# A change to a kernel

A Trainium2 kernel in Tile for eight cores. Each change is traced through the code before it is run; then its result is given, and at the end why.

## The inputs

From the reference program:

~~~python
kernel_name = 'mk_recurrent_d1_jaxref_r4_74a9dc'
~~~

The reference program's inputs, by name, type and shape, before any split over the cores:

~~~text
L0_attn_x: bfloat16 [8, 512, 256]
L0_attn_Wq: bfloat16 [256, 256]
L0_attn_bq: bfloat16 [256]
L0_attn_Wdown: bfloat16 [256, 64]
L0_attn_bdown: bfloat16 [64]
L0_attn_Wup: bfloat16 [64, 512]
L0_attn_bup: bfloat16 [512]
L0_attn_Wout: bfloat16 [256, 256]
L0_attn_bout: bfloat16 [256]
L0_ffn_W_qkv: bfloat16 [256, 768]
L0_ffn_b_qkv: bfloat16 [768]
L0_ffn_W_gate: bfloat16 [256, 8]
L0_ffn_b_gate: bfloat16 [8]
L0_ffn_W_experts: bfloat16 [8, 256, 256]
L0_ffn_b_experts: bfloat16 [8, 256]
~~~

## The kernel

This version passes the check below.

~~~python
import ml_dtypes
import numpy as np
import concourse.bass as bass
import concourse.tile as tile
from concourse import mybir
from concourse.libnrt import (
    PhysicalAddress,
    get_dma_mask_from_physical,
    logical_to_physical_core_id,
)
_N_CORES = 8
F32 = mybir.dt.float32
BF16 = mybir.dt.bfloat16
ACTF = mybir.ActivationFunctionType
ALU = mybir.AluOpType
AX = mybir.AxisListType
ENG = mybir.EngineType
T, D, H, HD, E, DL = 512, 256, 16, 16, 8, 64
NT = T // 128
NG = 4
def input_shard_spec():
    return {"L0_attn_x": (("core_a", "core_b", "hbm"), None, None)}
def _view(t, off, dims):
    b = t[:] if not isinstance(t, bass.AP) else t
    return bass.AP(b.tensor, b.offset + off, [b.ap[0], *[list(d) for d in dims]])
def _route(arm):
    base = arm.logical - arm.logical % 8
    phys = lambda r: logical_to_physical_core_id(base + r, arm.node_id_4, trn_type="TRN2")
    dst = phys(0)
    masks = [get_dma_mask_from_physical(phys(r), dst) for r in range(8)]
    return arm.logical % 8, masks, PhysicalAddress.from_phys(dst, node_id=arm.node_id_4)
def kernel(tc: tile.TileContext, ins: dict, outs: list) -> None:
    nc = tc.nc
    ins = {k: v[tuple(slice(None) for _ in v.shape)] for k, v in ins.items()}
    x_in = ins["L0_attn_x"][0]
    out = outs[0][:, :, :]
    ident_d = nc.inline_tensor(np.eye(128, dtype=np.float32).astype(ml_dtypes.bfloat16), name="ident_c")
    ind_d = nc.inline_tensor(np.repeat(np.eye(8, dtype=np.float32), 16, axis=0).astype(ml_dtypes.bfloat16), name="ind_c")
    with (
        tc.tile_pool(name="const", bufs=1) as cp,
        tc.tile_pool(name="work", bufs=2) as wp,
        tc.tile_pool(name="pp", bufs=4) as pp,
        tc.tile_pool(name="dram", bufs=1, space=bass.MemoryType.DRAM) as dp,
    ):
        recv = cp.tile([128, 8, NT, D], BF16, name="recv")
        with tc.collective(
            replica_groups=[list(range(8))], shared_outs=[recv[:]], sems=NT + 1
        ) as cc:
            with tc.manual_schedule(engines={ENG.PE, ENG.SP}):
                _body(tc, nc, ins, x_in, out, ident_d, ind_d, cp, wp, pp, dp, recv, cc)
def _body(tc, nc, ins, x_in, out, ident_d, ind_d, cp, wp, pp, dp, recv, cc):
    scpool = [tc.tile_pool(name=f"sc{i}", bufs=1, space=bass.MemoryType.PSUM, reuse_waits="tile") for i in range(2)]
    scps = [scpool[0].__enter__()]
    pa = tc.tile_pool(name="pa", bufs=5, space=bass.MemoryType.PSUM)
    mp = pa.__enter__()
    x_sb = cp.tile([128, NT, D], BF16, name="x_sb")
    xv = x_in.rearrange("(t p) d -> p t d", p=128)
    nc.sync.dma_start(out=x_sb[:, 0:2, :], in_=xv[:, 0:2, :])
    nc.scalar.dma_start(out=x_sb[:, 2:4, :], in_=xv[:, 2:4, :])
    ident = cp.tile([128, 128], BF16, name="ident")
    nc.sync.dma_start(out=ident[:], in_=ident_d[:, :])
    wqkv = cp.tile([128, 2, 3 * D], BF16, name="wqkv")
    wqv = ins["L0_ffn_W_qkv"].rearrange("(k p) c -> p k c", p=128)
    nc.sync.dma_start(out=wqkv[:, 0, :], in_=wqv[:, 0, :])
    nc.scalar.dma_start(out=wqkv[:, 1, :], in_=wqv[:, 1, :])
    bqkv = cp.tile([1, 3 * D], BF16, name="bqkv")
    nc.scalar.dma_start(out=bqkv[:], in_=ins["L0_ffn_b_qkv"].unsqueeze(0))
    wg = cp.tile([128, 2, E], BF16, name="wg")
    nc.sync.dma_start(out=wg[:], in_=ins["L0_ffn_W_gate"].rearrange("(k p) c -> p k c", p=128))
    bg = cp.tile([128, E], BF16, name="bg")
    nc.sync.dma_start(out=bg[:], in_=ins["L0_ffn_b_gate"].unsqueeze(0).broadcast_to([128, E]))
    wdn = cp.tile([128, 2, DL], BF16, name="wdn")
    nc.sync.dma_start(out=wdn[:], in_=ins["L0_attn_Wdown"].rearrange("(k p) c -> p k c", p=128))
    bdn = cp.tile([1, DL], BF16, name="bdn")
    nc.sync.dma_start(out=bdn[:], in_=ins["L0_attn_bdown"].unsqueeze(0))
    wup = cp.tile([128, 2 * D], BF16, name="wup")
    nc.gpsimd.memset(wup[:], 0.0)
    nc.sync.dma_start(out=wup[0:DL, :], in_=ins["L0_attn_Wup"][:, :])
    nc.sync.dma_start(out=wup[DL:DL + 1, :], in_=ins["L0_attn_bup"].unsqueeze(0))
    wq = cp.tile([128, 2, D], BF16, name="wq")
    nc.sync.dma_start(out=wq[:], in_=ins["L0_attn_Wq"].rearrange("(k p) c -> p k c", p=128))
    bqb = cp.tile([128, D], BF16, name="bqb")
    nc.sync.dma_start(out=bqb[:], in_=ins["L0_attn_bq"].unsqueeze(0).broadcast_to([128, D]))
    we = cp.tile([128, 2, E, D], BF16, name="we")
    for k in range(2):
        nc.sync.dma_start(
            out=we[:, k, :, :],
            in_=ins["L0_ffn_W_experts"][:, k * 128:(k + 1) * 128, :].rearrange("e p f -> p e f"),
        )
    be = cp.tile([128, D], BF16, name="be")
    nc.gpsimd.memset(be[:], 0.0)
    nc.sync.dma_start(out=be[0:E, :], in_=ins["L0_ffn_b_experts"][:, :])
    nc.sync.dma_start(out=be[32:33, :], in_=ins["L0_ffn_b_qkv"][2 * D:3 * D].unsqueeze(0))
    wo = cp.tile([128, 2, D], BF16, name="wo")
    nc.sync.dma_start(out=wo[:], in_=ins["L0_attn_Wout"].rearrange("(k p) c -> p k c", p=128))
    bo = cp.tile([128, D], BF16, name="bo")
    nc.sync.dma_start(out=bo[:], in_=ins["L0_attn_bout"].unsqueeze(0).broadcast_to([128, D]))
    ones = cp.tile([1, 1], BF16, name="ones")
    nc.vector.memset(ones[:], 1.0)
    eps = cp.tile([128, 1], F32, name="eps")
    nc.vector.memset(eps[:], 1e-5)
    kbd = [cp.tile([128, T // 16, 128], BF16, name=f"kbd{i}") for i in range(2)]
    vbd = [cp.tile([128, T // 16, 128], BF16, name=f"vbd{i}") for i in range(2)]
    warm = cp.tile([128, 512], BF16, name="warm")
    nc.vector.memset(warm[:], 0.0)
    nc.vector.memset(kbd[0][:], 0.0)
    ind = cp.tile([128, 8], BF16, name="ind")
    nc.gpsimd.dma_start(out=ind[:], in_=ind_d[:, :])
    latT = cp.tile([128, T], BF16, name="latT")
    nc.gpsimd.memset(latT[DL:128, :], 0.0)
    nc.gpsimd.memset(latT[DL:DL + 1, :], 1.0)
    vF = cp.tile([128, NT, H, HD + 1], BF16, name="vF")
    nc.gpsimd.memset(vF[:, :, :, HD:HD + 1], 1.0)
    cT = cp.tile([128, T], BF16, name="cT")
    nc.gpsimd.memset(cT[:], 0.0)
    nc.gpsimd.memset(cT[32:33, :], 1.0)
    io = cp.tile([128, E], F32, name="io")
    for e in range(E):
        nc.gpsimd.memset(io[:, e:e + 1], float(e))
    for z in (vbd[0], kbd[1], vbd[1]):
        nc.gpsimd.memset(z[:], 0.0)
    wps = mp.tile([128, 512], F32, name="wps", tag="b")
    for _ in range(10):
        nc.tensor.matmul(wps[:], lhsT=warm[:, 0:128], rhs=warm[:], start=True, stop=True)
    st = cp.tile([128, NT, 6], F32, name="st")
    mv = cp.tile([128, NT, 2], F32, name="mv")
    sd = cp.tile([128, NT], F32, name="sd")
    rstd = cp.tile([128, NT], F32, name="rstd")
    xn = cp.tile([128, NT, D], BF16, name="xn")
    xnT = cp.tile([128, 2, T], BF16, name="xnT")
    nc.scalar.activation(out=sd[:, 0:1], in_=eps[:], func=ACTF.Sqrt)
    for hf in range(2):
        h2 = slice(2 * hf, 2 * hf + 2)
        for t in (2 * hf, 2 * hf + 1):
            nc.vector.bn_stats(out=st[:, t, :], in_=x_sb[:, t, :])
            nc.vector.bn_aggr(out=mv[:, t, :], in_=st[:, t, :])
        nc.scalar.activation(out=sd[:, h2], in_=mv[:, h2, 1], func=ACTF.Sqrt, bias=eps[:, 0:1])
    edum = cp.tile([128, 1], F32, name="edum")
    nc.scalar.activation(out=edum[:], in_=sd[:, 3:4], func=ACTF.Exp, scale=0.0)
    def ln(hf):
        h2 = slice(2 * hf, 2 * hf + 2)
        nc.vector.reciprocal(out=rstd[:, h2], in_=sd[:, h2])
        pt = mp.tile([128, 2, 512], BF16, name="pt", tag="b")
        for t in (2 * hf, 2 * hf + 1):
            nc.vector.tensor_scalar(
                out=xn[:, t, :], in0=x_sb[:, t, :], scalar1=mv[:, t, 0:1], scalar2=rstd[:, t:t + 1],
                op0=ALU.subtract, op1=ALU.mult,
            )
            for k in range(2):
                nc.tensor.transpose(
                    out=pt[:, k, (t % 2) * 128:(t % 2 + 1) * 128], in_=xn[:, t, k * 128:(k + 1) * 128],
                    identity=ident[:]
                )
        nc.vector.tensor_copy(out=xnT[:, :, hf * 256:hf * 256 + 256], in_=pt[:, :, 0:256])
    def head(g, j):
        o, b = divmod(g, 2)
        return 8 * b + 2 * j + o
    bF = cp.tile([128, 4], F32, name="bF")
    bd = cp.tile([DL, 1], F32, name="bd")
    def biases():
        pbq = mp.tile([128, 512], F32, name="pbq", tag="b")
        for b in range(2):
            for i in range(2):
                nc.tensor.matmul(pbq[:, 2 * b + i:2 * b + i + 1],
                                 lhsT=bqkv[0:1, i * D + 128 * b:i * D + 128 * b + 128], rhs=ones[0:1, 0:1],
                                 start=True, stop=True)
        nc.tensor.matmul(pbq[0:DL, 8:9], lhsT=bdn[0:1, :], rhs=ones[0:1, 0:1], start=True, stop=True)
        nc.vector.tensor_copy(out=bF[:], in_=pbq[:, 0:4])
        nc.vector.tensor_copy(out=bd[:], in_=pbq[0:DL, 8:9])
    qkF = [cp.tile([128, 2, T], BF16, name=f"qkF{g}") for g in range(NG)]
    def projF(b, lo, hi):
        cs = slice(lo, hi)
        for i in range(2):
            ps = mp.tile([128, 512], F32, name="ps", tag="b")
            for k in range(2):
                nc.tensor.matmul(ps[:, 0:hi - lo], lhsT=wqkv[:, k, i * D + 128 * b:i * D + 128 * b + 128],
                                 rhs=xnT[:, k, cs], start=(k == 0), stop=(k == 1))
            bias = bF[:, 2 * b + i:2 * b + i + 1]
            if i == 1:
                nc.scalar.activation(out=qkF[b][:, i, cs], in_=ps[:, 0:hi - lo], func=ACTF.Identity, bias=bias)
            else:
                nc.vector.tensor_scalar(out=qkF[b][:, i, cs], in0=ps[:, 0:hi - lo], scalar1=bias, scalar2=None,
                                        op0=ALU.add)
    def shift(b):
        nc.sync.dma_start(out=qkF[2 + b][0:112, :, :], in_=qkF[b][16:128, :, :])
    def projVF(t2):
        ps = mp.tile([128, 512], F32, name="ps", tag="b")
        for t in (2 * t2, 2 * t2 + 1):
            for k in range(2):
                nc.tensor.matmul(
                    ps[:, (t % 2) * D:(t % 2 + 1) * D], lhsT=xnT[:, k, t * 128:(t + 1) * 128],
                    rhs=wqkv[:, k, 2 * D:3 * D], start=(k == 0), stop=(k == 1),
                )
        nc.vector.tensor_copy(
            out=vF[:, 2 * t2:2 * t2 + 2, :, 0:HD], in_=ps[:].rearrange("p (t h d) -> p t h d", t=2, h=H)
        )
    moe_sb = cp.tile([128, NT, D], F32, name="moe_sb")
    s_sb = cp.tile([128, NT, D], F32, name="s_sb")
    acc = {}
    def scores(us, sc):
        for kt in range(NT):
            for i, (c, g, j) in enumerate(us):
                r = slice(32 * j, 32 * j + 16)
                nc.tensor.matmul(
                    sc[:, i, kt * 128:(kt + 1) * 128], lhsT=qkF[g][r, 1, kt * 128:(kt + 1) * 128],
                    rhs=qkF[g][r, 0, c * 128:(c + 1) * 128], start=True, stop=True,
                )
    def pvmul(us, p):
        for i, (c, g, j) in enumerate(us):
            if c not in acc:
                acc[c] = [accp.tile([128, H, HD + 1], F32, name="accF", tag="acc"), 0]
            a = acc[c][0]
            h = head(g, j)
            for kt in range(NT):
                nc.tensor.matmul(a[:, h, :], lhsT=p[:, i, kt * 128:(kt + 1) * 128], rhs=vF[:, kt, h, :],
                                 start=(kt == 0), stop=(kt == NT - 1))
            acc[c][1] += 1
            if c < NT - 1:
                if acc[c][1] == H:
                    fin1(c, 0, H)
            elif acc[c][1] == H // 2:
                fin1(c, 0, H // 2)
                fin2(c, 0, H // 2)
                store(c, 0, H // 2)
            elif acc[c][1] == H:
                fin1(c, H // 2, H)
                fin2(c, H // 2, H)
                store(c, H // 2, H)
    zs = [cp.tile([128, D], F32, name=f"z{c}") for c in range(NT)]
    ys = [cp.tile([128, D], BF16, name=f"y{c}") for c in range(NT)]
    def fin1(c, h0, h1):
        with tc.high_priority():
            a = acc[c][0]
            n = h1 - h0
            rec = wp.tile([128, H], F32, name="recF")
            nc.vector.reciprocal(out=rec[:, 0:n], in_=a[:, h0:h1, HD])
            nc.vector.tensor_tensor(
                out=zs[c][:, h0 * HD:h1 * HD].rearrange("p (h d) -> p h d", h=n), in0=a[:, h0:h1, 0:HD],
                in1=rec[:, 0:n].unsqueeze(2).broadcast_to([128, n, HD]), op=ALU.mult,
            )
    def fin2(c, h0=0, h1=H):
        cs = slice(h0 * HD, h1 * HD)
        n = (h1 - h0) * HD
        z, y = zs[c][:, cs], ys[c][:, cs]
        nc.vector.tensor_tensor(out=z, in0=z, in1=moe_sb[:, c, cs], op=ALU.add)
        th = wp.tile([128, D], F32, name="th")
        nc.scalar.activation(out=th[:, 0:n], in_=z, func=ACTF.Tanh, scale=0.5)
        u = wp.tile([128, D], F32, name="u")
        nc.vector.tensor_tensor(out=u[:, 0:n], in0=z, in1=s_sb[:, c, cs], op=ALU.mult)
        w = wp.tile([128, D], F32, name="w")
        nc.vector.scalar_tensor_tensor(out=w[:, 0:n], in0=th[:, 0:n], scalar=1.0, in1=u[:, 0:n], op0=ALU.add, op1=ALU.mult)
        nc.vector.tensor_tensor(out=y, in0=w[:, 0:n], in1=x_sb[:, c, cs], op=ALU.add)
        send(c, cs)
    def sem_of(c, cs):
        return cc.sems[c + (cs.start > 0)]
    def send(c, cs):
        for arm in tc.SwitchCoreId([ENG.Pool]):
            rank, masks, dst = _route(arm)
            cc.remote_dma(
                recv[:, rank, c, cs], ys[c][:, cs], remote_sem=sem_of(c, cs), pid=dst.pnc, routing_id=dst.rid,
                dma_engine_mask=masks[rank],
            )
    def store(c, h0=0, h1=H):
        cs = slice(h0 * HD, h1 * HD)
        ov = out.rearrange("r (c p) d -> c p r d", p=128)
        for arm in tc.SwitchCoreId([ENG.Pool, ENG.SP]):
            rank, masks, dst = _route(arm)
            if rank == 0:
                cc.wait_inc(sem_of(c, cs), sum(m.bit_count() for m in masks), acquire=[recv[:, :, c, cs]])
                nc.sync.dma_start(out=ov[c][:, :, cs], in_=recv[:, :, c, cs])
    NB = T // 8
    bo2 = cp.tile([128, D], F32, name="bo2")
    qd = cp.tile([128, NT, HD, H], BF16, name="qd")
    kd = cp.tile([128, NT, HD, H], BF16, name="kd")
    vn = cp.tile([128, NT, H, HD], BF16, name="vn")
    qD = dp.tile([T, D], BF16, name="qD")
    kD = dp.tile([T, D], BF16, name="kD")
    vD = dp.tile([T, D], BF16, name="vD")
    oD = dp.tile([T, D], BF16, name="oD")
    dD = dp.tile([T, H], F32, name="dD")
    qx = [cp.tile([128, NB // 2, H], BF16, name=f"qx{i}") for i in range(2)]
    def lat(hf):
        cs = slice(hf * 256, hf * 256 + 256)
        pl = mp.tile([128, 512], F32, name="pl", tag="b")
        for k in range(2):
            nc.tensor.matmul(pl[0:DL, 0:256], lhsT=wdn[:, k, :], rhs=xnT[:, k, cs], start=(k == 0), stop=(k == 1))
        nc.vector.tensor_scalar(out=latT[0:DL, cs], in0=pl[0:DL, 0:256], scalar1=bd[:, 0:1], scalar2=None, op0=ALU.add)
    def L_proj(t):
        ts_ = slice(t * 128, (t + 1) * 128)
        pk = mp.tile([128, 512], F32, name="pk", tag="b")
        nc.tensor.matmul(pk[:], lhsT=latT[:, ts_], rhs=wup[:], start=True, stop=True)
        pkv = pk[:].rearrange("p (g d) -> p g d", g=H)
        nc.scalar.copy(out=kd[:, t, :, :], in_=pkv[:, :, 0:16].rearrange("p g d -> p d g"))
        nc.scalar.copy(out=vn[:, t, :, :], in_=pkv[:, :, 16:32])
        pq = mp.tile([128, 512], F32, name="pq", tag="b")
        for k in range(2):
            nc.tensor.matmul(pq[:, 0:D], lhsT=xnT[:, k, ts_], rhs=wq[:, k, :], start=(k == 0), stop=(k == 1))
        nc.vector.tensor_tensor(
            out=qd[:, t, :, :], in0=pq[:, 0:D].rearrange("p (h d) -> p d h", h=H),
            in1=bqb[:].rearrange("p (h d) -> p d h", h=H), op=ALU.add,
        )
    def L_store(hf):
        rows, tt = slice(hf * 256, hf * 256 + 256), slice(2 * hf, 2 * hf + 2)
        for sb, dr in ((kd, kD), (vn, vD), (qd, qD)):
            nc.sync.dma_start(out=dr[rows, :].rearrange("(t p) c -> p t c", p=128),
                              in_=sb[:, tt, :, :].rearrange("p t a b -> p t (a b)"))
    def L_load(hf):
        rows = slice(hf * 256, hf * 256 + 256)
        for eng, dr, bd_ in ((nc.gpsimd, vD, vbd), (nc.sync, kD, kbd)):
            src = dr[rows, :].rearrange("(n t) (d g) -> t d n g", t=8, d=16)
            for t8 in range(8):
                eng.dma_start(out=bd_[hf][16 * t8:16 * t8 + 16, :, 16 * t8:16 * t8 + 16], in_=src[t8])
        nc.sync.dma_start(out=qx[hf][:], in_=qD[rows, :].rearrange("(n t) (d h) -> (t d) n h", t=8, d=16))
    et, dn = {}, {}
    def L_scores(hf, sc):
        for n in range(NB // 2):
            nc.tensor.matmul(sc[:, 0, n * H:(n + 1) * H], lhsT=kbd[hf][:, n, :], rhs=qx[hf][:, n, :], start=True, stop=True)
    def L_exp(hf, sc):
        et[hf] = wp.tile([128, NB // 2, H], BF16, name="et")
        nc.scalar.activation(out=et[hf][:].rearrange("p n h -> p (n h)"), in_=sc[:, 0, :], func=ACTF.Exp, scale=0.25)
    def L_pv(hf, sc):
        nc.tensor.matmul(sc[0:8, 1, :], lhsT=ind[:], rhs=et[hf][:].rearrange("p n h -> p (n h)"), start=True, stop=True)
        for n in range(NB // 2):
            nc.tensor.matmul(sc[:, 0, n * H:(n + 1) * H], lhsT=vbd[hf][:, n, :], rhs=et[hf][:, n, :], start=True, stop=True)
    def L_ev(hf, sc):
        rows = slice(hf * 256, hf * 256 + 256)
        dS = wp.tile([8, NB // 2, H], F32, name="dS")
        nc.vector.tensor_copy(out=dS[:].rearrange("p n h -> p (n h)"), in_=sc[0:8, 1, :])
        oS = wp.tile([128, NB // 2, H], BF16, name="oS")
        with tc.high_priority():
            nc.vector.tensor_copy(out=oS[:].rearrange("p n h -> p (n h)"), in_=sc[:, 0, :])
        nc.sync.dma_start(out=dD[rows, :].rearrange("(n t) h -> t n h", t=8), in_=dS[:])
        nc.sync.dma_start(out=oD[rows, :].rearrange("(n t) (d h) -> (t d) n h", t=8, d=16), in_=oS[:])
        dt_ = wp.tile([128, 2, H], F32, name="dt")
        nc.sync.dma_start(out=dt_[:], in_=dD[rows, :].rearrange("(t p) h -> p t h", p=128))
        ot = wp.tile([128, 2, HD, H], BF16, name="ot")
        nc.sync.dma_start(out=ot[:].rearrange("p t d h -> p t (d h)"), in_=oD[rows, :].rearrange("(t p) c -> p t c", p=128))
        dn[hf] = [dt_, ot]
    def L_tr(hf):
        dt_, ot = dn[hf]
        rc = wp.tile([128, 2, H], F32, name="rcL")
        nc.vector.reciprocal(out=rc[:], in_=dt_[:])
        o = wp.tile([128, 2, H, HD], BF16, name="oL")
        po = mp.tile([128, 2, 2, 256], BF16, name="po", tag="b")
        for i in range(2):
            nc.vector.tensor_tensor(out=o[:, i, :, :].rearrange("p h d -> p d h"), in0=ot[:, i, :, :],
                                    in1=rc[:, i, :].unsqueeze(1).broadcast_to([128, HD, H]), op=ALU.mult)
            for k in range(2):
                nc.tensor.transpose(out=po[:, i, k, 0:128], in_=_view(o, i * D + k * 128, [[1, 128]]), identity=ident[:])
        oT = wp.tile([128, 2, 2, 128], BF16, name="oT")
        nc.vector.tensor_copy(out=oT[:], in_=po[:, :, :, 0:128])
        dn[hf] = oT
    def L_out(hf):
        oT = dn[hf]
        pso = mp.tile([128, 2, D], F32, name="pso", tag="b")
        for i in range(2):
            for k in range(2):
                nc.tensor.matmul(pso[:, i, :], lhsT=oT[:, i, k, :], rhs=wo[:, k, :], start=(k == 0), stop=(k == 1))
        nc.vector.scalar_tensor_tensor(
            out=s_sb[:, 2 * hf:2 * hf + 2, :], in0=pso[:], scalar=0.5,
            in1=bo2[:].unsqueeze(1).broadcast_to([128, 2, D]), op0=ALU.mult, op1=ALU.add,
        )
    def gating1():
        pg = mp.tile([128, 512], F32, name="pg", tag="b")
        for t in range(NT):
            for k in range(2):
                nc.tensor.matmul(pg[:, t * E:(t + 1) * E], lhsT=xnT[:, k, t * 128:(t + 1) * 128],
                                 rhs=wg[:, k, :], start=(k == 0), stop=(k == 1))
        lg = cp.tile([128, NT, E], F32, name="lg")
        nc.vector.tensor_tensor(
            out=lg[:], in0=pg[:, 0:NT * E].rearrange("p (t e) -> p t e", t=NT),
            in1=bg[:].unsqueeze(1).broadcast_to([128, NT, E]), op=ALU.add,
        )
        m8 = cp.tile([128, NT, E], F32, name="m8")
        i8 = cp.tile([128, NT, E], mybir.dt.uint32, name="i8")
        for t in range(NT):
            nc.vector.max(out=m8[:, t, :], in_=lg[:, t, :])
            nc.vector.max_index(out=i8[:, t, :], in_max=m8[:, t, :], in_values=lg[:, t, :])
        idx = cp.tile([128, NT, 2], F32, name="idx")
        nc.vector.tensor_copy(out=idx[:], in_=i8[:, :, 0:2])
        dl = cp.tile([128, NT, E], F32, name="dl")
        nc.vector.tensor_tensor(out=dl[:], in0=lg[:], in1=m8[:, :, 0:1].broadcast_to([128, NT, E]), op=ALU.subtract)
        eg = cp.tile([128, NT, E], F32, name="eg")
        nc.scalar.activation(out=eg[:], in_=dl[:], func=ACTF.Exp)
        sg = cp.tile([128, NT], F32, name="sg")
        nc.vector.tensor_reduce(out=sg[:], in_=eg[:], axis=AX.X, op=ALU.add)
        rg = cp.tile([128, NT], F32, name="rg")
        nc.vector.reciprocal(out=rg[:], in_=sg[:])
        mk = cp.tile([128, NT, 2, E], F32, name="mk")
        iob = io[:].unsqueeze(1).broadcast_to([128, NT, E])
        for i in range(2):
            nc.vector.tensor_tensor(out=mk[:, :, i, :], in0=iob, in1=idx[:, :, i:i + 1].broadcast_to([128, NT, E]),
                                    op=ALU.is_equal)
        nc.vector.tensor_tensor(out=mk[:, :, 0, :], in0=mk[:, :, 0, :], in1=mk[:, :, 1, :], op=ALU.add)
        nc.vector.tensor_tensor(out=eg[:], in0=eg[:], in1=rg[:].unsqueeze(2).broadcast_to([128, NT, E]), op=ALU.mult)
        cb = cp.tile([128, NT, E], BF16, name="cb")
        nc.vector.tensor_tensor(out=cb[:], in0=eg[:], in1=mk[:, :, 0, :], op=ALU.mult)
        return cb
    def gating2(cb):
        pc = mp.tile([128, 1024], BF16, name="pc", tag="b")
        for t in range(NT):
            nc.tensor.transpose(out=pc[0:E, t * 128:(t + 1) * 128], in_=cb[:, t, :], identity=ident[:])
        nc.vector.tensor_copy(out=cT[0:E, :], in_=pc[0:E, 0:T])
        cd = dp.tile([E, T], BF16, name="cd")
        nc.sync.dma_start(out=cd[:], in_=cT[0:E, :])
        return cT, cd
    def gating3():
        cT, cd = st_moe["c"]
        for hf in range(2):
            cbc = cp.tile([128, E, 256], BF16, name=f"cbc{hf}")
            nc.sync.dma_start(
                out=cbc[:], in_=cd[:, hf * 256:hf * 256 + 256].unsqueeze(0).broadcast_to([128, E, 256])
            )
            st_moe["b", hf] = cbc
            st_moe["xs", hf] = cp.tile([128, E, 2, 256], BF16, name=f"xs{hf}")
    st_moe = {}
    def moe_xs(hf, e0):
        cbc, xs = st_moe["b", hf], st_moe["xs", hf]
        for e in range(e0, e0 + 4):
            nc.vector.tensor_tensor(
                out=xs[:, e, :, :], in0=xnT[:, :, hf * 256:hf * 256 + 256],
                in1=cbc[:, e, :].unsqueeze(1).broadcast_to([128, 2, 256]), op=ALU.mult
            )
    def moe_mm(t, part):
        cT, xs = st_moe["c"][0], st_moe["xs", t // 2]
        ts_ = slice(t * 128, (t + 1) * 128)
        if part == 0:
            st_moe[t] = mp.tile([128, 512], F32, name="pm", tag="b")
            nc.tensor.matmul(st_moe[t][:, 0:D], lhsT=cT[:, ts_], rhs=be[:], start=True, stop=False)
        pm = st_moe[t]
        for e in range(4 * part, 4 * part + 4):
            for k in range(2):
                nc.tensor.matmul(pm[:, 0:D], lhsT=xs[:, e, k, (t % 2) * 128:(t % 2) * 128 + 128], rhs=we[:, k, e, :],
                                 start=False, stop=(e == E - 1 and k == 1))
        if part == 1:
            nc.vector.tensor_copy(out=moe_sb[:, t, :], in_=pm[:, 0:D])
    units = [(c, g, j) for c in range(NT) for g in ((0, 1, 2, 3) if c < NT - 1 else (0, 2, 1, 3)) for j in range(4)]
    groups = [units[0:2]] + [units[i:i + 3] for i in range(2, 62, 3)] + [units[62:64]]
    items = [("F", u) for u in groups]
    for pos, it in ((6, ("A", 0)), (9, ("B", 0)), (11, ("A", 1)), (14, ("B", 1))):
        items.insert(pos, it)
    todo = {}
    def at(i, *fns):
        todo.setdefault(i, []).extend(fns)
    def gate2():
        st_moe["c"] = gating2(cb)
    at(0, lambda: L_store(1))
    at(0, lambda: gating3(), lambda: L_load(1))
    at(0, lambda: nc.gpsimd.tensor_scalar(out=bo2[:], in0=bo[:], scalar1=0.5, scalar2=None, op0=ALU.mult))
    for i in range(4):
        at(1 + i, lambda i=i: moe_xs(i // 2, 4 * (i % 2)))
    at(4, lambda: moe_mm(0, 0))
    at(5, lambda: moe_mm(0, 1))
    at(7, lambda: moe_mm(1, 0))
    at(8, lambda: moe_mm(1, 1))
    at(10, lambda: moe_mm(2, 0))
    at(12, lambda: moe_mm(2, 1))
    at(13, lambda: moe_mm(3, 0))
    at(15, lambda: moe_mm(3, 1))
    at(16, lambda: L_tr(0))
    at(17, lambda: L_out(0), lambda: fin2(0), lambda: fin2(1), lambda: store(0), lambda: store(1))
    at(19, lambda: L_tr(1))
    at(20, lambda: L_out(1))
    at(22, lambda: fin2(2), lambda: store(2))
    n = len(items)
    sct, pt = {}, {}
    def mm(i):
        kind, u = items[i]
        sct[i] = scps[i % 2].tile([128, 3, T], F32, name="scores", tag="sc")
        {"F": scores, "A": L_scores, "B": L_pv}[kind](u, sct[i])
    def act(i):
        kind, u = items[i]
        if kind == "F":
            m = len(u)
            pt[i] = pp.tile([128, 3, T], BF16, name="p")
            nc.scalar.activation(out=pt[i][:, 0:m, :], in_=sct[i][:, 0:m, :], func=ACTF.Exp, scale=0.25)
        else:
            (L_exp if kind == "A" else L_ev)(u, sct[i])
    ln(0)
    ln(1)
    biases()
    projF(0, 0, 256)
    lat(0)
    projF(0, 256, T)
    shift(0)
    cb = gating1()
    lat(1)
    L_proj(0)
    mm(0)
    act(0)
    L_proj(1)
    L_store(0)
    projF(1, 0, T)
    shift(1)
    projVF(0)
    projVF(1)
    L_proj(2)
    L_proj(3)
    gate2()
    L_load(0)
    pa.__exit__(None, None, None)
    scps.append(scpool[1].__enter__())
    with (
        tc.tile_pool(name="acc", bufs=1, space=bass.MemoryType.PSUM, reuse_waits="tile") as accp,
        tc.tile_pool(name="misc", bufs=1, space=bass.MemoryType.PSUM, reuse_waits="tile") as mp,
    ):
        for i in range(n):
            if i:
                act(i)
            if i + 1 < n:
                mm(i + 1)
            for fn in todo.get(i, ()):
                fn()
            if i and items[i - 1][0] == "F":
                pvmul(items[i - 1][1], pt[i - 1])
        pvmul(items[n - 1][1], pt[n - 1])
    for p in reversed(scpool):
        p.__exit__(None, None, None)
~~~

## The check

Each version is built for the chip and then run in the instruction-level simulator with its race detector on. The run must end, and the outputs must be finite and agree with the reference within bounds. A version can fail by a data race, a semaphore race, a deadlock, NaN or inf, wrong values, a read of memory that it has not written, or a refusal by the build. The simulator fills memory that was never written with NaN and refuses most reads of bytes that still belong to an earlier tile. Tile gives a tile its slot at its first write; tiles of one tag take their slots in the order in which the code first writes them, while other ready work may be reordered; a deadlock over slots is found when the kernel is built.

## Change 1, to the kernel above

~~~diff
--- before.py
+++ after.py
@@ -39,7 +39,7 @@
     with (
         tc.tile_pool(name="const", bufs=1) as cp,
         tc.tile_pool(name="work", bufs=2) as wp,
-        tc.tile_pool(name="pp", bufs=4) as pp,
+        tc.tile_pool(name="pp", bufs=5) as pp,
         tc.tile_pool(name="dram", bufs=1, space=bass.MemoryType.DRAM) as dp,
     ):
         recv = cp.tile([128, 8, NT, D], BF16, name="recv")
@@ -208,7 +208,7 @@
     def pvmul(us, p):
         for i, (c, g, j) in enumerate(us):
             if c not in acc:
-                acc[c] = [accp.tile([128, H, HD + 1], F32, name="accF", tag="acc"), 0]
+                acc[c] = [_view(accp.tile([128, 512], F32, name="accF", tag="acc"), 0, [[HD + 1, H], [1, HD + 1]]), 0]
             a = acc[c][0]
             h = head(g, j)
             for kt in range(NT):
@@ -428,39 +428,39 @@
             st_moe[t] = mp.tile([128, 512], F32, name="pm", tag="b")
             nc.tensor.matmul(st_moe[t][:, 0:D], lhsT=cT[:, ts_], rhs=be[:], start=True, stop=False)
         pm = st_moe[t]
-        for e in range(4 * part, 4 * part + 4):
-            for k in range(2):
-                nc.tensor.matmul(pm[:, 0:D], lhsT=xs[:, e, k, (t % 2) * 128:(t % 2) * 128 + 128], rhs=we[:, k, e, :],
-                                 start=False, stop=(e == E - 1 and k == 1))
-        if part == 1:
+        for i in range((0, 5, 11)[part], (5, 11, 16)[part]):
+            e, k = divmod(i, 2)
+            nc.tensor.matmul(pm[:, 0:D], lhsT=xs[:, e, k, (t % 2) * 128:(t % 2) * 128 + 128], rhs=we[:, k, e, :],
+                             start=False, stop=(i == 15))
+        if part == 2:
             nc.vector.tensor_copy(out=moe_sb[:, t, :], in_=pm[:, 0:D])
     units = [(c, g, j) for c in range(NT) for g in ((0, 1, 2, 3) if c < NT - 1 else (0, 2, 1, 3)) for j in range(4)]
     groups = [units[0:2]] + [units[i:i + 3] for i in range(2, 62, 3)] + [units[62:64]]
     items = [("F", u) for u in groups]
-    for pos, it in ((6, ("A", 0)), (9, ("B", 0)), (11, ("A", 1)), (14, ("B", 1))):
+    for pos, it in ((8, ("A", 0)), (10, ("B", 0)), (12, ("A", 1)), (14, ("B", 1))):
         items.insert(pos, it)
     todo = {}
     def at(i, *fns):
         todo.setdefault(i, []).extend(fns)
     def gate2():
         st_moe["c"] = gating2(cb)
-    at(0, lambda: L_store(1))
-    at(0, lambda: gating3(), lambda: L_load(1))
-    at(0, lambda: nc.gpsimd.tensor_scalar(out=bo2[:], in0=bo[:], scalar1=0.5, scalar2=None, op0=ALU.mult))
-    for i in range(4):
-        at(1 + i, lambda i=i: moe_xs(i // 2, 4 * (i % 2)))
-    at(4, lambda: moe_mm(0, 0))
-    at(5, lambda: moe_mm(0, 1))
-    at(7, lambda: moe_mm(1, 0))
-    at(8, lambda: moe_mm(1, 1))
-    at(10, lambda: moe_mm(2, 0))
-    at(12, lambda: moe_mm(2, 1))
-    at(13, lambda: moe_mm(3, 0))
-    at(15, lambda: moe_mm(3, 1))
-    at(16, lambda: L_tr(0))
-    at(17, lambda: L_out(0), lambda: fin2(0), lambda: fin2(1), lambda: store(0), lambda: store(1))
-    at(19, lambda: L_tr(1))
-    at(20, lambda: L_out(1))
+    def keep_warm(k):
+        f = accp.tile([128, 512], F32, name="accF", tag="acc")
+        for _ in range(k):
+            nc.tensor.matmul(f[:], lhsT=warm[:, 0:128], rhs=warm[:], start=True, stop=True)
+    at(0, gate2, lambda: projVF(0), lambda: projVF(1))
+    at(1, lambda: L_proj(2), lambda: L_proj(3), lambda: L_store(1), gating3, lambda: L_load(0), lambda: L_load(1))
+    at(1, lambda: nc.gpsimd.tensor_scalar(out=bo2[:], in0=bo[:], scalar1=0.5, scalar2=None, op0=ALU.mult))
+    at(3, lambda: moe_xs(0, 0), lambda: moe_xs(0, 4))
+    at(4, lambda: moe_xs(1, 0), lambda: moe_xs(1, 4))
+    for t, its in enumerate(((5, 6, 8), (10, 12, 14), (17, 18, 19), (22, 23, 24))):
+        for part, i in enumerate(its):
+            at(i, lambda t=t, part=part: moe_mm(t, part))
+    at(15, lambda: L_tr(0))
+    at(16, lambda: L_out(0))
+    at(17, lambda: fin2(0), lambda: fin2(1), lambda: store(0), lambda: store(1))
+    at(20, lambda: L_tr(1))
+    at(21, lambda: L_out(1))
     at(22, lambda: fin2(2), lambda: store(2))
     n = len(items)
     sct, pt = {}, {}
@@ -482,37 +482,40 @@
     projF(0, 0, 256)
     lat(0)
     projF(0, 256, T)
-    shift(0)
     cb = gating1()
     lat(1)
-    L_proj(0)
     mm(0)
     act(0)
+    shift(0)
+    projF(1, 0, T)
+    L_proj(0)
     L_proj(1)
     L_store(0)
-    projF(1, 0, T)
     shift(1)
-    projVF(0)
-    projVF(1)
-    L_proj(2)
-    L_proj(3)
-    gate2()
-    L_load(0)
     pa.__exit__(None, None, None)
     scps.append(scpool[1].__enter__())
-    with (
-        tc.tile_pool(name="acc", bufs=1, space=bass.MemoryType.PSUM, reuse_waits="tile") as accp,
-        tc.tile_pool(name="misc", bufs=1, space=bass.MemoryType.PSUM, reuse_waits="tile") as mp,
-    ):
-        for i in range(n):
-            if i:
-                act(i)
-            if i + 1 < n:
-                mm(i + 1)
-            for fn in todo.get(i, ()):
-                fn()
-            if i and items[i - 1][0] == "F":
-                pvmul(items[i - 1][1], pt[i - 1])
-        pvmul(items[n - 1][1], pt[n - 1])
-    for p in reversed(scpool):
+    early = tc.tile_pool(name="early", bufs=2, space=bass.MemoryType.PSUM, reuse_waits="tile")
+    mp = early.__enter__()
+    late = []
+    pend = []
+    for i in range(n):
+        if i:
+            act(i)
+        if items[i][0] == "F":
+            pend.append(i)
+        if i == 3:
+            early.__exit__(None, None, None)
+            for nm in ("acc", "misc"):
+                late.append(tc.tile_pool(name=nm, bufs=1, space=bass.MemoryType.PSUM, reuse_waits="tile"))
+            accp, mp = [p.__enter__() for p in late]
+        if i + 1 < n:
+            mm(i + 1)
+        for fn in todo.get(i, ()):
+            fn()
+        if i == 3:
+            keep_warm(3)
+        while i >= 3 and pend and (pend[0] < i or i == n - 1):
+            k = pend.pop(0)
+            pvmul(items[k][1], pt[k])
+    for p in reversed(scpool[:1] + [scpool[1]] + late):
         p.__exit__(None, None, None)
~~~

### Trace

1. Hunks in order.
- `pp` goes from 4 to 5 buffers: 3 KiB more SBUF per partition.
- `acc[c]` becomes a `_view` of a `[128, 512]` F32 tile, tag `acc`: one bank.
- `moe_mm` has three parts, split 0–5, 5–11 and 11–16 of 16 (e, k) pairs. The copy to `moe_sb` moves to `part == 2`.
- The A and B items sit at 8, 10, 12, 14.
- The `todo` table is rewritten. `keep_warm` is new and writes an `accF` tile.
- `gate2`, `projVF`, `L_proj(2)`, `L_proj(3)` and `L_load(0)` move into the loop.
- Pool `early` (2 banks) lives until i == 3, then `acc` and `misc` replace it. `pend` delays `pvmul`.

2. Does PSUM fit? One score tile `[128, 3, 512]` F32 is 6 KiB, three banks. `sc0` 3 + `pa` 5 = 8. After `pa` exits: 3 + 3 + `early` 2 = 8. After `early` exits: 3 + 3 + 1 + 1 = 8. The pools leave in stack order: misc, acc, sc1, sc0. Fits.

3. Is the new acc view legal? `[[HD + 1, H], [1, HD + 1]]` gives 16 heads with step 17, so 272 elements of 512. `a[:, h, :]` and `a[:, h0:h1, HD]` index it as before, inside one bank. The Trainium skill's bank limit of 512 fp32 per matmul holds, also for `keep_warm`. Heads accumulate one after another, so one head's `start` does not break another head's open group. Closed.

4. Does `keep_warm(3)` block the one acc slot? It runs at i = 3 after `late` is entered and before the `while` loop. Its tile is written by three matmuls, `warm` was set by `nc.vector.memset(warm[:], 0.0)`, and nothing reads the tile afterwards. The c = 0 accumulator is first written later on the same in-order PE. No cycle appears.

5. Do five `p` buffers suffice? At i = 3, `pend` is [0, 1, 2, 3], with four tiles live; trips pop 0, 1, 2. At i = 4 `act(4)` takes the fifth slot, then 3 is popped. `act(5)` needs slot 0, freed by `pvmul` of item 0, earlier in program order and depending on nothing later. From then on each trip pops everything below i. At the end, i == n - 1 also pops the last. The 3 KiB growth of `pp` is small.

6. Which item holds which group? Units are 64. Group 0 holds 0–1, group k (1 to 20) holds 3k-1 to 3k+1, and group 21 holds 62–63. With four inserts, n = 26. Groups 0–7 are items 0–7, group 8 is item 9, group 9 item 11, group 10 item 13, and group k ≥ 11 is item k + 4.

7. Do moved early blocks find their inputs? `gate2` at 0 uses `cb` from `gating1`. `projVF` at 0 uses `xnT`. `L_proj(2)` and `L_proj(3)` at 1 use `latT` from `lat(1)`, followed by `L_store(1)`. `gating3` at 1 uses `st_moe["c"]`, set at 0. `L_load` 0 and 1 follow both stores. `moe_xs` at 3 and 4 uses `cbc`. `mm(8)`, issued at i = 7, uses `kbd` and `qx`. `vF` is first read at i = 3. `mm(0)` reads only `qkF[0]`, and `projF(1)`, `shift(0)`, `shift(1)` precede the loop. All closed.

8. Does the single `misc` slot get a second tile while `pm` is open? `pm` of t = 0 spans 5–8, t = 1 spans 10–14, t = 2 spans 17–19, t = 3 spans 22–24. `L_tr(0)` and `L_out(0)` are at 15 and 16, `L_tr(1)` and `L_out(1)` at 20 and 21. No overlap. Every pair index 0 to 15 is run once, with `stop=(i == 15)`.

9. Latent chain: `L_exp(0)` at 8, `L_pv` issued at i = 9, `L_ev(0)` at 10, `L_tr(0)` at 15. Half 1: 12, 13, 14, 20. `s_sb` half 0 is ready at 16, half 1 at 21. In order.

10. `fin2(0)` and `fin2(1)` at 17: c = 1 ends with unit 31, in group 10, item 13, popped at i = 14, so `fin1(1)` has written `zs[1]`. `moe_sb` rows 0 and 1 are written at 8 and 14. Good. `fin2(2)` at 22: unit 47 is in group 16, item 20, popped at i = 21. `moe_sb` row 2 is written at 19. Good.

11. The last chunk does not use `todo` but is driven by `pvmul`: `elif acc[c][1] == H // 2:` calls `fin2(c, 0, H // 2)`. For c = 3 the units are 48–63, so the eighth is unit 55. Group 18 holds 53, 54, 55, and is item 22. It is popped at i = 23, because `pend[0] < i` with 22 < 23. Is `moe_sb[:, 3, :]` written by then?

12. The table gives t = 3 the trips `(22, 23, 24)`. At i = 23 the `todo` runs `moe_mm(3, 1)`, which has no copy. The copy `nc.vector.tensor_copy(out=moe_sb[:, t, :], in_=pm[:, 0:D])` is under `if part == 2:` and comes at i = 24. At i = 23 `fin2(3, 0, 8)` traces `nc.vector.tensor_tensor(out=z, in0=z, in1=moe_sb[:, c, cs], op=ALU.add)` with c = 3 and cs = 0:128. No other line writes `moe_sb`. In program order the read precedes the only write, so Tile records the later copy as a write after a read and holds it behind. The order is therefore fixed, no race arises, and the read is of bytes never written.

13. What follows? `moe_sb` is one buffer in the `const` pool, with its slot taken at the t = 0 copy. Row 3 has not been written by any tile use seen, so it holds the fill, NaN. `z` becomes NaN, then `th`, `u`, `w` and `ys[3][:, 0:128]`, which are sent and stored. The second half, finished after the loop's last trips, reads the row after i = 24 and is sound.

14. Semaphores: `sem_of` still gives 0, 1, 2, 3 and 4, each used once per send. SP order puts `store(0)` after both `L_ev` chains. No hang is found.

15. Weighing: the one fault is certain on every schedule, since dependencies follow program order. The unwritten read shows as NaN in the first half of chunk 3. Nothing before it stops the build or the run. The forecast is NaN on the way to the output, with the unwritten-read letter as the close alternative.

Verdict before the run: it produces NaN or inf (chance of passing: 4 in 100).

### Result

The version read memory that it had not written, or went out of bounds.

~~~text
concourse.bass_interp.WorkerFailure: Worker process crashed during simulation: 1 (exit code 1), 2 (exit code 1), 3 (exit code 1), 4 (exit code 1), 5 (exit code 1), 6 (exit code 1), 7 (exit code 1), 8 (exit code 1)
Worker 1 raised RuntimeError: Attempt to read data for sbuf tensor moe_sb_223 (id: 47) accessed memory that's uninitialized
(The other workers' errors are in this exception's `raised`, and on stderr.)
~~~

## Trying a fix

Steps 11 to 13 found this: `moe_sb_223` (id 47), named by worker 1, is the tile whose row 3 is read at i = 23, one trip before its copy. A repair can run part 2 of t = 3 by trip 23, whose `todo` precedes the `while`.

~~~diff
--- before.py
+++ after.py
@@ -454,5 +454,5 @@
     at(3, lambda: moe_xs(0, 0), lambda: moe_xs(0, 4))
     at(4, lambda: moe_xs(1, 0), lambda: moe_xs(1, 4))
-    for t, its in enumerate(((5, 6, 8), (10, 12, 14), (17, 18, 19), (22, 23, 24))):
+    for t, its in enumerate(((5, 6, 8), (10, 12, 14), (17, 18, 19), (22, 23, 23))):
         for part, i in enumerate(its):
             at(i, lambda t=t, part=part: moe_mm(t, part))
~~~

Parts 1 and 2 of t = 3 now run in order in the `todo` of trip 23, so the copy to row 3 precedes `fin2(3, 0, 8)`. The start stays at 22, after `L_out(1)` at 21, so the single `misc` slot is never asked for twice, and no space total changes. The other rows are copied at 8, 14 and 19, before their readers at 17 and 22. A second fault hidden behind the stopped run is the remaining risk, and looks small. Chance of passing: 91 in 100.

The patched version passed the check.

The run confirms the patch, which was not run on a chip. It cures the fault: the copy of row 3 is now written ahead of the half-chunk `fin2`, and the single `misc` slot stays free of overlap. It gives up the last step of the three-trip spread, since 11 of the 16 pairs of t = 3 now fall in trip 23. No other row has the slip.

## Why change 1 failed

Dependencies follow written order. A read written before the only write of its bytes is not made to wait for it; the later write waits behind the read instead. The code decides this, and the message supplies the refusal.

In the passing kernel `at(15, lambda: moe_mm(3, 1))` made the copy eight trips before the half-chunk read at 23.

A chip would be harmed (not run): the add would take stale SBUF bytes into columns 0:128 of chunk 3's output.

The trace in hindsight. The cause was right and failure was forecast, but not the form in which it shows. Steps 11 and 12 decided it.

Step 13 is wrong in "`z` becomes NaN, then `th`, `u`, `w` and `ys[3][:, 0:128]`, which are sent and stored": the simulator refused the read itself, so no NaN travelled. Step 15 repeats this with "The unwritten read shows as NaN". Step 13 also errs in "finished after the loop's last trips": unit 63 is in item 25, popped inside trip 25 by `i == n - 1`.

The trace named no second fault, and the patched version showed none.

To carry over. When a trip table for a producer is rewritten beside a consumer driven by a counter, compute the trip of the consumer's earliest partial call, here the half-chunk `fin2`, and check that the producer's final copy is written before it, including the order within one trip.
